# A change to a kernel

A Trainium2 kernel in raw Bass. Each change is traced through the code before it is run; then its result is given, and at the end why.

## The inputs

From the reference program:

~~~python
kernel_name = 'mk_seq_postln_d1_jaxref_r4_386a6e'
_drawn_inputs = setup_inputs
def setup_inputs(seed: int=0):
    np.random.seed(seed)
    _w = jnp.asarray
    def _L0_attn_setup():
        import jax, jax.numpy as jnp
        import numpy as np
        B, N, D = (2, 1024, 512)
        H, DH, W = (8, 128, 128)
        SCALE = 8.0
        def _l2norm(t):
            return t / jnp.maximum(jnp.linalg.norm(t, axis=-1, keepdims=True), 1e-12)
        key = jax.random.key(seed)
        ks = jax.random.split(key, 5)
        return {'x': jax.random.normal(ks[0], (B, N, D), jnp.float32), 'Wq': jax.random.normal(ks[1], (H * DH, D), jnp.float32) * 0.02, 'Wkv': jax.random.normal(ks[2], (2 * H * DH, D), jnp.float32) * 0.02, 'q_scale': jnp.ones((DH,), jnp.float32), 'k_scale': jnp.ones((DH,), jnp.float32), 'Wg': jax.random.normal(ks[3], (H, D), jnp.float32) * 0.02, 'bg': jnp.zeros((H,), jnp.float32), 'Wo': jax.random.normal(ks[4], (D, H * DH), jnp.float32) * 0.02}
    _L0_attn_in = _L0_attn_setup()
    def _L0_ffn_setup():
        import jax, jax.numpy as jnp
        import numpy as np
        B, S, DIM = (2, 512, 512)
        INTER = 256
        E = 8
        K = 2
        N_SHARED = 1
        ROUTE_SCALE = 1.0
        key = jax.random.key(seed)
        ks = jax.random.split(key, 8)
        s_in = 1.0 / np.sqrt(DIM)
        s_hid = 1.0 / np.sqrt(INTER)
        return {'x': jax.random.normal(ks[0], (B, S, DIM), dtype=jnp.float32), 'gate_w': jax.random.normal(ks[1], (E, DIM), dtype=jnp.float32) * s_in, 'w1': jax.random.normal(ks[2], (E, INTER, DIM), dtype=jnp.float32) * s_in, 'w2': jax.random.normal(ks[3], (E, DIM, INTER), dtype=jnp.float32) * s_hid, 'w3': jax.random.normal(ks[4], (E, INTER, DIM), dtype=jnp.float32) * s_in, 'ws1': jax.random.normal(ks[5], (N_SHARED * INTER, DIM), dtype=jnp.float32) * s_in, 'ws2': jax.random.normal(ks[6], (DIM, N_SHARED * INTER), dtype=jnp.float32) * s_hid, 'ws3': jax.random.normal(ks[7], (N_SHARED * INTER, DIM), dtype=jnp.float32) * s_in}
    _L0_ffn_in = _L0_ffn_setup()
    _d = {'L0_attn_x': _L0_attn_in['x'], 'L0_attn_Wq': _L0_attn_in['Wq'], 'L0_attn_Wkv': _L0_attn_in['Wkv'], 'L0_attn_q_scale': _L0_attn_in['q_scale'], 'L0_attn_k_scale': _L0_attn_in['k_scale'], 'L0_attn_Wg': _L0_attn_in['Wg'], 'L0_attn_bg': _L0_attn_in['bg'], 'L0_attn_Wo': _L0_attn_in['Wo'], 'L0_ffn_gate_w': _L0_ffn_in['gate_w'], 'L0_ffn_w1': _L0_ffn_in['w1'], 'L0_ffn_w2': _L0_ffn_in['w2'], 'L0_ffn_w3': _L0_ffn_in['w3'], 'L0_ffn_ws1': _L0_ffn_in['ws1'], 'L0_ffn_ws2': _L0_ffn_in['ws2'], 'L0_ffn_ws3': _L0_ffn_in['ws3']}
    _x0 = _d['L0_attn_x']
    _d['L0_attn_x'] = jax.random.normal(jax.random.fold_in(jax.random.key(seed), 1), (4, 1024, 512), dtype=_x0.dtype)
    del _x0
    return _d
def setup_inputs(seed=0):
    import zlib
    import numpy as np
    out = dict(_drawn_inputs(seed))
    spreads = {'L0_attn_q_scale': (1.0, 0.6), 'L0_attn_k_scale': (1.0, 0.6), 'L0_attn_bg': (0.0, 0.8)}
    factors = {'L0_attn_Wq': 2.705, 'L0_attn_Wg': 5.837}
    for name, (base, spread) in spreads.items():
        noise = np.random.default_rng([zlib.crc32(name.encode()), seed]).standard_normal(out[name].shape)
        drawn = base * np.exp(spread * noise) if base else spread * noise
        out[name] = jnp.asarray(drawn.astype(out[name].dtype))
    for name, factor in factors.items():
        out[name] = (out[name] * factor).astype(out[name].dtype)
    return out
~~~

## The kernel

This version passes the check below. Parts that the changes do not touch are left out, as marked.

~~~python
from contextlib import ExitStack
import concourse.bass as bass
from concourse import mybir
ALU = mybir.AluOpType
ACT = mybir.ActivationFunctionType
F32 = mybir.dt.float32
F32R = mybir.dt.float32r
BF16 = mybir.dt.bfloat16
U32 = mybir.dt.uint32
I32 = mybir.dt.int32
AX_X = mybir.AxisListType.X
P = 128
D = 512
# ... lines 14 to 16 left out
NT = T // P
BLOCKS = 8
E = 8
I = 256
IC = I // P
EPS = 1e-5
BIG = 1e38
GRP = 512
HPG = GRP // P
NX = (2 * T + E * (P - 1)) // P
# ... lines 27 to 31 left out
NQ = NX + NT
# ... lines 33 to 36 left out
def block_kernel(nc, x, xT, wqkvT, woT, wo, wgT, bg, qs, ks, gateT, w13T, w2T, out):
    x2_d = nc.dram_tensor("x2_d", [T, D], F32, kind="Internal").ap()
    slot_d = nc.dram_tensor("slot_d", [SLOTS, 2], F32, kind="Internal").ap()
    eo_d = nc.dram_tensor("eo_d", [2 * T + 4 * P, D], F32, kind="Internal").ap()
    zero_d = nc.dram_tensor("zero_d", [P, D], F32, kind="Internal").ap()
    with ExitStack() as ctx:
        def sem(name):
            return ctx.enter_context(nc.semaphore(name))
        def sbuf(stack, name, shape, dt=F32):
            return stack.enter_context(nc.sbuf_tensor(name, shape, dt))
        bank = [ctx.enter_context(nc.psum_tensor(f"bank{i}", [P, GRP], F32)) for i in range(8)]
        psA, psS, psT, psO, psY = bank[0:2], bank[2:4], bank[4:6], bank[6], bank[7]
        ident = sbuf(ctx, "ident", [P, P])
        rstd = sbuf(ctx, "rstd", [P, 1])
        nhalf = sbuf(ctx, "nhalf", [P, HPG])
        bn6 = sbuf(ctx, "bn6", [P, 6])
# ... lines 53 to 136 left out
        ga = sbuf(s3, "ga", [P, 4, 2, D])
        gb = sbuf(s3, "gb", [P, 4, 2, D])
        oo = sbuf(s3, "oo", [P, 2, 2, D])
        mv2 = sbuf(s3, "mv2", [P, 2, 2, 2])
        rs2 = sbuf(s3, "rs2", [P, 2, 2])
# ... lines 142 to 256 left out
        w13_in = [sem(f"w13_in{i}") for i in range(E)]
        f_hi = sem("f_hi")
        f_lo = sem("f_lo")
        sh_lo = sem("sh_lo")
        sh2_in = sem("sh2_in")
        sh2_hi = sem("sh2_hi")
        sh2_lo = sem("sh2_lo")
        w2_in = [sem(f"w2_in{i}") for i in range(2)]
        w2_hi = sem("w2_hi")
        w2_lo = sem("w2_lo")
        gt_lo = sem("gt_lo")
        bx_in = [sem(f"bx_in{i}") for i in range(5)]
        bxg_in = [sem(f"bxg_in{i}") for i in range(4)]
        idxc_s = sem("idxc_s")
        dstc_s = sem("dstc_s")
        tx_s = sem("tx_s")
        bx_hi = sem("bx_hi")
        bx_lo = sem("bx_lo")
        h_s = sem("h_s")
        sil_s = sem("sil_s")
        g_s = sem("g_s")
        tg_s = sem("tg_s")
        gt_s = sem("gt_s")
        eo_s = sem("eo_s")
        res_s2 = sem("res_s2")
        wres_s = sem("wres_s")
        eo_out = [sem(f"eo_out{i}") for i in range(4)]
        exo_out = [sem(f"exo_out{i}") for i in range(4)]
        g_in = [sem(f"g_in{i}") for i in range(4)]
        zero_in = sem("zero_in")
# ... lines 287 to 292 stand in the diff
        frs = sem("frs")
        fnm = sem("fnm")
        o_s = sem("o_s")
        o_out = [sem(f"o_out{i}") for i in range(2)]
        turns = {e.engine: sem(f"turns{n}") for n, e in enumerate((nc.sync, nc.gpsimd, nc.vector, nc.tensor))}
        block = ctx.enter_context(nc.Block())
        PROJ = ["q0", "k0", "q1", "k1", "v0", "v1", "v2"]
        QKV_COLS = {"q0": 0, "k0": H * P, "q1": GRP, "k1": H * P + GRP, "v0": 2 * H * P, "v1": 2 * H * P + GRP,
                    "v2": 2 * H * P + GRP + GRP // 2}
        QKV_WIDTH = {"v1": GRP // 2, "v2": GRP // 2 + H + E}
        PROJ_QK = ["q0", "k0", "q1", "k1"]
        W_LOADS = ["q0", "k0", "q1", "k1", "v0", "v1"]
        def projected(s, name):
            return 7 * s + PROJ.index(name) + 1
        NW = 8
        FIRST_BANK = {"q0": bank[0], "k0": bank[1], "q1": bank[2], "k1": bank[3], "v0": bank[4], "v1": bank[5], "v2": psY}
        def in_steps(eng, step):
            for s in range(3 * G):
                step(s, s % G, group=((s - 4) // G if s >= 4 else None))
            with eng.Fori(3, NG) as i:
                for j in range(G):
                    step(G * i + j, j, middle=True, group=i - 2)
        def routed(g, k):
            return 2 + RS * g + k
        def settled(eng):
            eng.sem_inc(turns[eng.engine], 1)
        def stages(s, middle):
            return (middle or s < NT), (middle or 1 <= s <= NT), (middle or s >= 2)
        def kind(q):
            return None if q < 0 or q >= NQ else "ex" if S1 <= q < S1 + NX else "sh"
        def row(q, q0):
            return q - S1 if kind(q0) == "ex" else q if q0 < S1 else q - NX
        def interior(q):
            return S1 + 4 <= q < S1 + NX - 4
        def taken(q, q0):
            return (res_s2 if kind(q0) == "sh" else wres_s), row(q, q0) + 1
        def stored(q, q0):
            return (eo_out if kind(q0) == "sh" else exo_out)[q0 % 4], 4 * (row(q, q0) - q0 % 4) + 16
        def result(q0):
            return eo[:, q0 % 4, :] if q0 % 4 < 2 else eo_b[:, q0 % 4 - 2, :]
        def place(q0):
            return (q0 + 2) % 4 if kind(q0) == "ex" else row(q0, q0) % 5
        def rows_of(q0):
            b = place(q0)
            return bx[:, b, :] if b < 4 else bx2[:, b - 4, :]
        def landed(q, q0):
            if kind(q0) == "ex":
                return bxg_in[place(q0)], 4 * (row(q, q0) - q0 % 4) + 16
            return bx_in[place(q0)], 16 * (row(q, q0) // 5 + 1)
        def place_free(q, q0):
            if kind(q0) == "ex" and q0 >= S1 + 4:
                return tx_s, q - 3
            before = max(p for p in range(q0) if place(p) == place(q0))
            return tx_s, before + 1
        def tile_steps(eng, step):
            for q in range(3, S1 + 8):
                step(q, q)
            with eng.Fori((S1 + 8) // 4, (S1 + NX - 4) // 4) as i:
                for k in range(4):
                    step(4 * i + k, S1 + 8 + k)
            for q in range(S1 + NX - 4, NQ + 1):
                step(q, q)
        PAIRS = NT // 2
        FIRST = S1 + NX
# ... lines 357 to 362 stand in the diff
        assert sorted(ORDER) == list(range(PAIRS))
        assert all(c < EARLY or at >= 2 * c + 2 - S1 for c, at in zip(ORDER, AT))
        AFTER = range(PAIRS, PAIRS + 2)
        def pair_at(q0):
            return AT.index(q0 - FIRST) if q0 - FIRST in AT else None
        def z_of(n):
            c = ORDER[n]
            return ga[:, n % 4, :, :] if c < EARLY else zs[:, 2 * c - S1:2 * c - S1 + 2, :]
        def lates(n):
            return sum(1 for c in ORDER[:n + 1] if c >= EARLY)
        @block.sync
        def _(sp):
            sp.dma_start(xt[:, 0, :, :], xT[:, 0:P].rearrange("(c p) n -> p c n", p=P)).then_inc(xt_in[0], 16)
            for n in range(6):
                c0 = [0, H * P, GRP, H * P + GRP, 2 * H * P, 2 * H * P + GRP][n]
                sp.dma_start(stage[n], wqkvT[:, c0:c0 + GRP].rearrange("(c p) n -> p c n", p=P)).then_inc(w_in[n], 16)
                if n == 3:
                    sp.dma_start(wo_n[:, :, :], wo.rearrange("(c p) k -> p c k", p=P)).then_inc(wo_n_in, 16)
            def weights(e):
                src = w13T[e, :, :].rearrange("(c p) n -> p c n", p=P)
                sp.dma_start(w13_f[e][:, :, :], src).then_inc(w13_in[e], 16)
            def load(q, q0):
                sp.dma_start(rows_of(q0), x2_d[row(q, q0) * P:(row(q, q0) + 1) * P, :]).then_inc(bx_in[place(q0)], 16)
            def store_rows(w, par):
                sp.wait_ge(x2_s, w + 1)
                settled(sp)
                for dst in (x2_d, eo_d):
                    sp.dma_start(dst[bass.ds(w * P, P), :], xr[:, par, 0:D]).then_inc(x2_out[par], 16)
                sp.dma_start(eo_d[bass.ds(w * P + T, P), :], zero_d).then_inc(zero_out, 16)
            def step(s, j, middle=False, group=None):
# ... lines 393 to 427 left out
            for q in range(3):
                load(q, q)
            weights(0)
            sp.wait_ge(sim_s, 4 * NT)
            sp.dma_start(sh2_raw[:, :, :], w2T[E, :, :].rearrange("(c p) n -> p c n", p=P)).then_inc(sh2_in, 16)
            load(3, 3)
            store_rows(NT - 2, 0)
            weights(1)
            weights(2)
            weights(3)
            store_rows(NT - 1, 1)
            sp.wait_ge(wo_s, 2 * NT)
            load(4, 4)
            def load_second(q, q0):
                b = q0 % 2
                if q0 >= S1 + 2:
                    sp.wait_ge(w2_lo, row(q, q0) - 1)
                    settled(sp)
                e = nc.values_load(expert_of[0:1, bass.ds(row(q, q0), 1)], engines=[mybir.EngineType.SP], min_val=0,
                                   max_val=E - 1, skip_runtime_bounds_check_because="it is a count cut off at E - 1")
                sp.dma_start(w2_raw[:, b, :, :],
                             w2T[bass.ds(e, 1), :, :].rearrange("a (c p) n -> p (a c) n", p=P)).then_inc(w2_in[b], 16)
            def load_pair(n):
                b, c = n % 4, ORDER[n]
                if n >= 4:
                    sp.wait_ge(o_s, 2 * (n - 4) + 2)
                for dst, src in ((ga, eo_d), (gb, eo_d[T:2 * T, :])):
                    sp.dma_start(dst[:, b, :, :],
                                 src[c * 2 * P:(c + 1) * 2 * P, :].rearrange("(t p) n -> p t n", p=P))\
                      .then_inc(g_in[b], 16)
# ... lines 458 to 464 stand in the diff
                    store_pair(n - 2)
                if n + 2 < PAIRS:
                    load_pair(n + 2)
            def step(q, q0):
                par = q0 % 2
                if q0 + 1 == S1:
                    sp.wait_ge(experts_s, 1)
                if kind(q0 + 1) == "ex":
                    load_second(q + 1, q0 + 1)
                for k in ((5, 6) if q0 == 3 else (q0 + 3,)):
                    if kind(k) == "sh":
                        sp.wait_ge(*place_free(k, k))
                        load(k, k)
                if 3 <= q0 < E - 1:
                    weights(q0 + 1)
                if q0 == FIRST + 2:
                    for i in range(4):
                        sp.wait_ge(exo_out[i], 16 * NX // 4)
                    sp.wait_ge(h_s, FIRST)
                    load_pair(0)
                    load_pair(1)
                if pair_at(q0) is not None:
                    combine(pair_at(q0))
            tile_steps(sp, step)
            for n in AFTER:
                combine(n)
            for q in o_out:
                sp.wait_ge(q, 16 * NT // 2)
        @block.gpsimd
        def _(pool):
            def split_x(s, par, first=False):
# ... lines 496 to 501 left out
                pool.tensor_tensor(xl[:, par, :, :], xt[:, par, :, :], xh[:, par, :, :].bitcast(F32), ALU.subtract)\
# ... lines 503 to 508 left out
            pool.memset(nhalf[:, :], -0.5).then_inc(consts, 1)
# ... lines 510 to 564 left out
            def next_ids(g):
                pool.wait_ge(scat, 32 * G * (g + 1))
                settled(pool)
                pool.tensor_scalar(rec[:, :, :, 0], rec[:, :, :, 0], float(G * P), None, ALU.add).then_inc(rec_id, 1)
            def power(n, first=False):
# ... lines 570 to 572 left out
                pool.tensor_tensor(rnorm[:, :], ssmax[:, :], nhalf[:, :], ALU.pow).then_inc(rn_s, 1)
            def normalise(u, g):
                pool.wait_ge(gs_s, 2 * u + g + 1)
                pool.wait_ge(exp_s, 2 * u + g + 1)
                pool.tensor_tensor(pp[:, g * HPG:(g + 1) * HPG, :], pp[:, g * HPG:(g + 1) * HPG, :],
                                   gs[:, g * HPG:(g + 1) * HPG].unsqueeze(2).to_broadcast([P, HPG, 2 * P]),
                                   ALU.mult).then_inc(pn_s, 1)
            def row_power(w):
                pool.wait_ge(ve_s, w + 1)
                pool.tensor_tensor(rstd[:, :], vareps[:, :], nhalf[:, 0:1], ALU.pow).then_inc(rstd_s, 1)
# ... lines 583 to 607 left out
            pool.tensor_tensor(sh13l[:, :, :], sh_raw[:, :, :], sh13h[:, :, :].bitcast(F32), ALU.subtract).then_inc(sh_lo, 1)
# ... lines 609 to 618 left out
                pool.wait_ge(scat, 16 * NSC)
                pool.indirect_dma_start(out=slot_t[0:NX, :], out_offset=None, in_=slot_d.rearrange("(r c) a -> r (c a)", c=P),
                                        in_offset=bass.IndirectOffsetOnAxis(blk_u[0:NX, 0:1], 0)).then_inc(tok_in, 16)
            def gather(q, q0):
                b = place(q0)
                pool.wait_ge(*place_free(q, q0))
                settled(pool)
                pool.tensor_copy(idxc[:, b, :], idx_u[:, bass.ds(row(q, q0), 1)]).then_inc(idxc_s, 1)
                pool.wait_ge(idxc_s, row(q, q0) + 1)
                settled(pool)
                pool.indirect_dma_start(out=bx[:, b, :], out_offset=None, in_=x2_d,
                                        in_offset=bass.IndirectOffsetOnAxis(idxc[:, b, :], 0)).then_inc(bxg_in[b], 16)
            def scatter_results(q, q0):
                if q0 >= S1 + 4:
                    pool.wait_ge(*stored(q - 4, q0 - 4))
                    settled(pool)
                pool.tensor_copy(dstc[:, q0 % 4, :], dst_u[:, bass.ds(row(q, q0), 1)]).then_inc(dstc_s, 1)
                pool.wait_ge(*taken(q, q0))
                settled(pool)
                pool.wait_ge(dstc_s, row(q, q0) + 1)
                settled(pool)
                if q0 == S1:
                    pool.wait_ge(zero_out, 16 * (NT + 4))
                    for i in eo_out:
                        pool.wait_ge(i, 16 * S1 // 4)
                pool.indirect_dma_start(out=eo_d, out_offset=bass.IndirectOffsetOnAxis(dstc[:, q0 % 4, :], 0),
                                        in_=result(q0), in_offset=None, compute_op=ALU.add).then_inc(exo_out[q0 % 4], 16)
            def z_store(k, k0):
                if k0 == 0:
                    for i in x2_out:
# ... lines 649 to 654 stand in the diff
                pool.tensor_tensor(ga[:, b, :, :], ga[:, b, :, :], gb[:, b, :, :], ALU.add).then_inc(gab_s, 1)
            def pair_power(n):
                b = n % 2
                pool.wait_ge(fmv, 2 * n + 2)
                if n >= 2:
                    pool.wait_ge(o_s, 2 * n - 2)
                pool.tensor_scalar(rs2[:, b, :], mv2[:, b, :, 1], EPS, None, ALU.add).then_inc(fve, 1)
                pool.tensor_scalar(nm2[:, b, :], mv2[:, b, :, 0], -1.0, None, ALU.mult).then_inc(fve, 1)
                pool.wait_ge(fve, 2 * n + 2)
                pool.tensor_tensor(rs2[:, b, :], rs2[:, b, :], nhalf[:, 0:2], ALU.pow).then_inc(frs, 1)
                pool.wait_ge(frs, n + 1)
                pool.tensor_tensor(nm2[:, b, :], nm2[:, b, :], rs2[:, b, :], ALU.mult).then_inc(fnm, 1)
            def step(q, q0):
                if kind(q0 + 3) == "ex":
                    if q0 + 3 == S1:
                        pool.wait_ge(idx_s, 1)
                        for i in x2_out:
                            pool.wait_ge(i, 32 * NT // 2)
                    gather(q + 3, q0 + 3)
                for k in ((0, 1) if q0 == 3 else (q0 - 2,)):
                    if k < S1:
                        z_store(k, k)
                if q0 == 6:
                    slot_table()
                if kind(q0 - 1) == "ex":
                    scatter_results(q - 1, q0 - 1)
                if q0 == FIRST + 2:
                    add_pair(0)
                if pair_at(q0) is not None:
# ... lines 684 to 690 stand in the diff
            act.dma_start(wgs[:, 0, :, :], wgT.rearrange("(c p) n -> p c n", p=P)).then_inc(wg_in, 16)
            act.dma_start(wgs[:, 1, :, :], gateT.rearrange("(c p) n -> p c n", p=P)).then_inc(wg_in, 16)
            act.dma_start(bgb[:, :], bg.partition_broadcast(P)).then_inc(small_in, 16)
            act.dma_start(qks[:, :], qs.rearrange("(p a) -> p a", a=1)).then_inc(small_in, 16)
            act.dma_start(ksc[:, :], ks.rearrange("(p a) -> p a", a=1)).then_inc(small_in, 16)
            def weight_high(n):
                if n < 6:
                    act.wait_ge(w_in[n], 16)
                    c0 = QKV_COLS[W_LOADS[n]]
                    act.activation(wh[:, :, c0:c0 + GRP], stage[n], ACT.Copy).then_inc(w_hi, 1)
                else:
                    c = slice((n - 6) * HPG, (n - 5) * HPG)
                    act.wait_ge(wo_in[n - 6], 16)
                    act.activation(woh[:, c, 0:D], wo_raw[:, c, 0:D], ACT.Copy).then_inc(w_hi, 1)
            weight_high(0)
            act.wait_ge(wg_in, 32)
            act.activation(wh[:, :, 3 * H * P:3 * H * P + H], wgs[:, 0, :, :], ACT.Copy)
            weight_high(1)
            weight_high(2)
            def weight_hi(e, chunks=slice(0, DC)):
                act.wait_ge(w13_in[e], 16)
                act.activation(w13h[:, e, chunks, :], w13_f[e][:, chunks, :], ACT.Copy).then_inc(f_hi, 1)
            def split_b(q, q0):
                par = q0 % 2
                act.wait_ge(tx_s, q + 1)
                if q0 >= 2:
                    act.wait_ge(h_s, q - 1)
                act.activation(bh[:, par, :, :], bank[par][:, :], ACT.Copy).then_inc(bx_hi, 1)
            def squares(s, j, n, first=False):
                act.wait_ge(proj, projected(s, PROJ_QK[j]))
# ... lines 721 to 824 left out
            def turned(q, q0):
                par = q0 % 2
                act.wait_ge(tg_s, q + 1)
                if q0 >= 2:
                    act.wait_ge(eo_s, q - 1)
                act.activation(gTh[:, par, :, :], bank[4 + par][:, 0:I], ACT.Copy).then_inc(gt_s, 1)
            def silu(q, q0):
# ... lines 832 to 835 left out
                act.activation(gg[:, par, :], bank[2 + par][:, 0:I], ACT.Silu).then_inc(sil_s, 1)
            def second_hi(q, q0):
                par = q0 % 2
                act.wait_ge(w2_in[par], 8 * (row(q, q0) - par) + 16)
                if q0 >= S1 + 2:
                    act.wait_ge(eo_s, q - 1)
                act.activation(w2h[:, par, :, :], w2_raw[:, par, :, :], ACT.Copy).then_inc(w2_hi, 1)
            def take_shared(q, q0):
                act.wait_ge(eo_s, q + 1)
# ... lines 845 to 847 left out
                act.activation(dst, bank[6 + q0 % 2][:, :], ACT.Copy).then_inc(res_s2, 1)
# ... lines 849 to 855 left out
            act.wait_ge(proj, 7 * NT)
            act.wait_ge(x_lo, NT + 1)
            act.activation(sh13h[:, :, :], sh_raw[:, :, :], ACT.Copy).then_inc(f_hi, 1)
            heads_T(u, 1, u % 2, True)
            route_exp(NG - 2)
            split_b(0, 0)
            exps(u, 0)
            split_b(1, 1)
            exps(u, 1)
            p_T(u, 0, False)
            o_high(u, 0, False)
            p_T(u, 1, False)
            o_high(u, 1, False)
            silu(0, 0)
            silu(1, 1)
            split_b(2, 2)
            shared_second()
            turned(0, 0)
            split_b(3, 3)
            turned(1, 1)
            silu(2, 2)
            route_exp(NG - 1)
            take_shared(0, 0)
            take_shared(1, 1)
            def normalise(n):
                act.wait_ge(fnm, n + 1)
                for k in range(2):
                    if n >= 2:
                        act.wait_ge(o_out[n % 2], 32 * (n // 2))
# ... lines 885 to 891 stand in the diff
                if q0 + 1 < NQ:
                    split_b(q + 1, q0 + 1)
                turned(q - 1, q0 - 1)
                if kind(q0) == "ex":
                    second_hi(q, q0)
                if 0 <= q0 - HIGH_AT < E:
                    weight_hi(q0 - HIGH_AT)
                if q0 < NQ:
                    silu(q, q0)
                if kind(q0 - 1) == "ex":
                    act.wait_ge(eo_s, q)
# ... lines 903 to 909 stand in the diff
            tile_steps(act, step)
            for n in AFTER:
                combine(n)
        @block.tensor
        def _(pe):
            def turn_tokens(q, q0):
                par = q0 % 2
                pe.wait_ge(*landed(q, q0))
                if q0 >= 2:
                    pe.wait_ge(bx_lo, q - 1)
                for c in range(DC):
                    mm = pe.transpose(bank[par][:, c * P:(c + 1) * P], rows_of(q0)[:, c * P:(c + 1) * P], ident[:, :])
                mm.then_inc(tx_s, 1)
            def expert_at(j):
                settled(pe)
                return nc.values_load(expert_of[0:1, bass.ds(j, 1)], engines=[mybir.EngineType.PE], min_val=0,
                                      max_val=E - 1, skip_runtime_bounds_check_because="it is a count cut off at E - 1")
            def hidden(q, q0, e=None, chunks=range(DC)):
                par = q0 % 2
                pe.wait_ge(bx_lo, q + 1)
                if q0 >= 2:
                    pe.wait_ge(g_s, q - 1)
                if q0 == 0:
                    pe.wait_ge(sh_lo, 1)
                if q0 == S1:
                    pe.wait_ge(f_lo, E)
                if kind(q0) == "ex":
                    hi, lo = (w[:, bass.ds(e, 1), :, :].rearrange("p a c n -> p (a c) n") for w in (w13h, w13l))
                else:
                    hi, lo = sh13h[:, :, :], sh13l[:, :, :]
                for c in chunks:
                    for k, (a, b) in enumerate(((bh, hi), (bh, lo), (bl, hi))):
                        mm = pe.matmul(bank[2 + par][:, :], a[:, par, c, :], b[:, c, :], start=(c == 0 and k == 0),
# ... lines 943 to 945 left out
            def turn_g(q, q0):
# ... lines 947 to 950 left out
                for m in range(IC):
                    mm = pe.transpose(bank[4 + par][:, m * P:(m + 1) * P], gg[:, par, m * P:(m + 1) * P], ident[:, :])
                mm.then_inc(tg_s, 1)
            def expert_out(q, q0):
# ... lines 955 to 960 left out
                if kind(q0) == "ex":
# ... lines 962 to 965 left out
                for m in range(IC):
                    for k, (a, b) in enumerate(((gTh, hi), (gTh, lo), (gTl, hi))):
                        mm = pe.matmul(bank[6 + par][:, :], a[:, par, m, :], b[:, m, :], start=(m == 0 and k == 0),
                                       stop=(m == IC - 1 and k == 2))
                mm.then_inc(eo_s, 1)
# ... lines 971 to 1175 left out
            def step(q, q0):
                if q0 == SLOT_Q:
# ... lines 1178 to 1180 left out
                    for n in range(2):
                        pe.transpose(bank[4 + q0 % 2][:, I + n * NX:I + (n + 1) * NX], rows[:, :, n], ident[0:NX, 0:NX])\
                          .then_inc(tok_turned, 1)
                if q0 + 1 < NQ:
# ... lines 1185 to 1187 left out
                e = expert_at(row(q, q0)) if kind(q0) == "ex" else None
                turn_g(q - 1, q0 - 1)
                if q0 < NQ:
                    hidden(q, q0, e)
                if q0 == 3:
                    pe.wait_ge(gt_lo, 2)
                    count_choices(NG - 1, bank[4 + q0 % 2][:, I:GRP])
# ... lines 1195 to 1197 left out
        def _(dve):
            dve.memset(vv[:, 1, :, :], 0.0).then_inc(kv_clear, 1)
            def weight_low(n):
# ... lines 1201 to 1206 left out
                dve.tensor_tensor(lo, raw, hi.bitcast(F32), ALU.subtract).then_inc(w_lo, 1)
            weight_low(0)
            dve.wait_ge(gate_sum, 1)
            dve.scalar_tensor_tensor(out=wgs[:, 1, :, :], in0=psO[:, 0:E].unsqueeze(1).to_broadcast([P, DC, E]),
                                     scalar=-1.0 / D, in1=wgs[:, 1, :, :], op0=ALU.mult, op1=ALU.add)\
# ... lines 1212 to 1215 left out
            dve.scalar_tensor_tensor(out=qks[:, :], in0=qks[:, :], scalar=-8.0, in1=ksc[:, :],
                                     op0=ALU.mult, op1=ALU.mult).then_inc(qks_s, 1)
            def weight_lo(e, half):
                c = slice(half * DC // 2, (half + 1) * DC // 2)
                dve.wait_ge(f_hi, e + 2)
                ins = dve.tensor_tensor(w13l[:, e, c, :], w13_f[e][:, c, :], w13h[:, e, c, :].bitcast(F32), ALU.subtract)
                if half == 1:
                    ins.then_inc(f_lo, 1)
            def split_b(q, q0):
                par = q0 % 2
                dve.wait_ge(bx_hi, q + 1)
                dve.tensor_tensor(bl[:, par, :, :].rearrange("p c n -> p (c n)"), bank[par][:, :],
                                  bh[:, par, :, :].rearrange("p c n -> p (c n)").bitcast(F32), ALU.subtract)\
                   .then_inc(bx_lo, 1)
            def sums(s, j, first=False):
# ... lines 1231 to 1234 left out
                dve.tensor_reduce(ssum[:, :], sq[:, :].rearrange("p (h d) -> p h d", d=P), AX_X, ALU.add)\
# ... lines 1236 to 1240 left out
            def scale(s, j, attn_on):
# ... lines 1242 to 1246 left out
                dve.tensor_tensor(qkn[:, j, :].rearrange("p (h d) -> p h d", d=P),
                                  b[:, :].rearrange("p (h d) -> p h d", d=P),
                                  rnorm[:, :].unsqueeze(2).to_broadcast([P, HPG, P]), ALU.mult).then_inc(scaled, 1)
            def heads_low(u, g, upar, first):
# ... lines 1251 to 1256 left out
                dve.scalar_tensor_tensor(out=qTl[:, heads, :].rearrange("p h d -> p (h d)"), in0=psT[0][:, :],
                                         scalar=qks[:, 0:1], in1=qTh[:, heads, :].rearrange("p h d -> p (h d)").bitcast(F32),
                                         op0=ALU.mult, op1=ALU.subtract).then_inc(trev, 1)
                dve.wait_ge(qk_hi, 4 * u + 2 * g + 2)
                dve.tensor_tensor(kTl[:, upar, heads, :].rearrange("p h d -> p (h d)"), psT[1][:, :],
                                  kTh[:, upar, heads, :].rearrange("p h d -> p (h d)").bitcast(F32), ALU.subtract)\
                   .then_inc(trev, 1)
            def mask_max(u, g, upar, first, banks=range(2)):
                for b in banks:
# ... lines 1266 to 1270 left out
                    for hh in range(2):
                        h = g * HPG + 2 * b + hh
                        dve.tensor_tensor_reduce(
                            pp[:, h, :], psS[b][:, hh * 2 * P:(hh + 1) * 2 * P],
                            mask[:, 1 - upar:3 - upar, :].rearrange("p k j -> p (k j)"), 1.0, 3e38, ALU.add, ALU.min,
                            neg_mx[:, h:h + 1]).then_inc(masked, 1)
            def gate_scale(u, g, first):
# ... lines 1278 to 1281 left out
                dve.scalar_tensor_tensor(out=gden[:, c], in0=ez[:, c], scalar=1.0, in1=esum[:, c],
                                         op0=ALU.add, op1=ALU.mult).then_inc(gden_s, 1)
# ... lines 1284 to 1287 left out
            def o_low(u, g):
                dve.wait_ge(o_hi, 2 * u + g + 1)
                dve.tensor_tensor(ol[:, g * HPG:(g + 1) * HPG, :].rearrange("p h d -> p (h d)"), psO[:, :],
                                  oh[:, g * HPG:(g + 1) * HPG, :].rearrange("p h d -> p (h d)").bitcast(F32),
                                  ALU.subtract).then_inc(o_lo, 1)
            def add_gate(s, par, first=False, early=False):
# ... lines 1294 to 1296 left out
                dve.tensor_tensor(zb[:, :], psY[:, GRP // 2:GRP // 2 + H], bgb[:, :], ALU.add)
# ... lines 1298 to 1300 left out
            def gate_low():
                dve.wait_ge(wg_split, 1)
                for n, cols in enumerate((slice(3 * H * P, 3 * H * P + H), slice(3 * H * P + H, NCOL))):
                    ins = dve.tensor_tensor(wl[:, :, cols], wgs[:, n, :, :], wh[:, :, cols].bitcast(F32), ALU.subtract)
# ... lines 1305 to 1320 left out
            def layernorm_stats(src, n, bn, m, v, prev):
                dve.bn_stats(bn6[:, :], src).then_inc(bn, 1)
                dve.wait_ge(bn, n + 1)
                settled(dve)
                dve.bn_aggr(mv[:, :], bn6[:, :]).then_inc(m, 1)
# ... lines 1326 to 1328 left out
                dve.tensor_scalar(vareps[:, :], mv[:, 1:2], EPS, None, ALU.add).then_inc(v, 1)
            def add_rows(w, par, half):
                if half == 0:
# ... lines 1332 to 1334 left out
                    dve.tensor_tensor(xr[:, par, D // 2:DG], psA[1][:, 0:DG - D // 2], xr[:, par, D // 2:DG], ALU.add)\
                       .then_inc(res_s, 1)
                else:
                    dve.wait_ge(wo_s, 2 * w + 2)
                    dve.tensor_tensor(xr[:, par, 0:D // 2], psY[:, 0:D // 2], xr[:, par, 0:D // 2], ALU.add)\
# ... lines 1340 to 1343 left out
            def finish_rows(w, par, t):
                dve.wait_ge(rstd_s, w + 1)
                dve.tensor_scalar(xr[:, par, :], xr[:, par, :], mv[:, 0:1], rstd[:, 0:1], ALU.subtract, ALU.mult)\
# ... lines 1347 to 1357 left out
            def route_shift(g, n):
                dve.wait_ge(lg_read, G * g + G)
                chained(dve.tensor_reduce(r_m[:, :], logits[:, :, :], AX_X, ALU.max), g - 1, n)
                chained(dve.tensor_tensor(shifted[:, :, :], logits[:, :, :], per_tile(r_m[:, :]), ALU.subtract), g - 1, n + 1)
            def route_choose(g, first=False, last=False):
# ... lines 1363 to 1368 left out
                chained(dve.tensor_reduce(r_m[:, :], scores_e[:, :, :], AX_X, ALU.add), g, 1)
                chained(dve.reciprocal(r_m[:, :], r_m[:, :]), g, 2)
                chained(dve.tensor_tensor(scores_e[:, :, :], scores_e[:, :, :], per_tile(r_m[:, :]), ALU.mult), g, 3)
                for k, (src, chosen) in enumerate(((scores_e, first_e), (left, second_e))):
# ... lines 1373 to 1375 left out
                    chained(dve.tensor_tensor(work[:, :, :], work[:, :, :], per_expert(rev[:, :]), ALU.mult), g, n + 2)
# ... lines 1377 to 1379 left out
                    if k == 0:
                        chained(dve.scalar_tensor_tensor(out=left[:, :, :], in0=chosen[:, :, :], scalar=-2.0,
                                                         in1=scores_e[:, :, :], op0=ALU.mult, op1=ALU.add), g, 9)
                chained(dve.tensor_tensor(both_e[:, :, :], first_e[:, :, :], second_e[:, :, :], ALU.add), g, 15)
            def route_rank(g, count, n):
                dve.wait_ge(counts, n)
                chained(dve.tensor_tensor(rank[:, :, :], count[:, 0:G * E].rearrange("p (t e) -> p t e", e=E),
                                          per_expert(carry[:, :]), ALU.add), g, 16)
                chained(dve.tensor_tensor(carry[:, :], count[:, G * E:G * E + E], carry[:, :], ALU.add), g, 17)
            def route_slots(g, n=20, dst=slot_u):
                for k, chosen in enumerate((first_e, second_e)):
                    chained(dve.tensor_tensor(work[:, :, :], rank[:, :, :], chosen[:, :, :], ALU.mult), g, n + 2 * k)
                    chained(dve.tensor_reduce(slot_w4[:, k, :], work[:, :, :], AX_X, ALU.add), g, n + 1 + 2 * k)
                chained(dve.tensor_copy(dst[:, :, :], slot_w4[:, :, :]), g, n + 4)
            def step(s, j, middle=False, group=None):
# ... lines 1395 to 1433 left out
                if u_first:
                    dve.wait_ge(wog_hi, 1)
                    dve.tensor_tensor(wol[:, :, D:DG], psO[:, 0:H * E].rearrange("p (h e) -> p h e", e=E),
                                      woh[:, :, D:DG].bitcast(F32), ALU.subtract).then_inc(wog_lo, 1)
# ... lines 1438 to 1450 left out
            def set_mask(s, i, first=False):
                if not first:
                    dve.wait_ge(masked, 8 * (s - 1))
                dve.tensor_scalar(mask[:, 2, :], mask[:, 0, :], flag[:, bass.ds(i, 1)], None, ALU.add)\
# ... lines 1455 to 1457 left out
            def gate_hidden(q, q0):
                par = q0 % 2
                dve.wait_ge(sil_s, q + 1)
                dve.tensor_tensor(gg[:, par, :], bank[2 + par][:, I:2 * I], gg[:, par, :], ALU.mult).then_inc(g_s, 1)
            def turned_low(q, q0):
# ... lines 1463 to 1466 left out
                if q0 >= 2:
                    dve.wait_ge(eo_s, q - 1)
                dve.tensor_tensor(gTl[:, par, :, :].rearrange("p c n -> p (c n)"), bank[4 + par][:, 0:I],
                                  gTh[:, par, :, :].rearrange("p c n -> p (c n)").bitcast(F32), ALU.subtract)\
                   .then_inc(gt_lo, 1)
            def second_low(q, q0):
                par = q0 % 2
                dve.wait_ge(w2_hi, row(q, q0) + 1)
                dve.tensor_tensor(w2l[:, par, :, :], w2_raw[:, par, :, :], w2h[:, par, :, :].bitcast(F32), ALU.subtract)\
# ... lines 1476 to 1496 left out
            dve.tensor_tensor(sh2l[:, :, :], sh2_raw[:, :, :], sh2h[:, :, :].bitcast(F32), ALU.subtract).then_inc(sh2_lo, 1)
# ... lines 1498 to 1514 left out
            def place_blocks():
                dve.wait_ge(b_const, 4)
                then(dve.tensor_tensor(small[:, 0, :], carry[:, :], e_base[:, :], ALU.subtract))
                then(dve.tensor_scalar(small_i[:, 0, :], small[:, 0, :], float(P - 1), None, ALU.add))
                then(dve.tensor_scalar(small_i[:, 1, :], small_i[:, 0, :], 7, None, ALU.arith_shift_right))
                then(dve.tensor_copy(small[:, 1, :], small_i[:, 1, :]))
                then(dve.tensor_tensor_scan(small[:, 2, :], ones_e[:, :], small[:, 1, :], 0.0, ALU.mult, ALU.add))
                then(dve.tensor_scalar(small[:, 3, :], small[:, 1, :], -1.0, float(T // P), ALU.mult, ALU.add))
                then(dve.tensor_scalar(small[:, 4, :], small[:, 2, :], jp[:, 0:1], None, ALU.is_le))
                then(dve.tensor_tensor(small[:, 5, :], small[:, 4, :], small[:, 3, :], ALU.mult))
                then(dve.tensor_reduce(blk_f[:, 0:1], small[:, 5, :], AX_X, ALU.add))
                then(dve.tensor_tensor(blk_f[:, 1:2], blk_f[:, 0:1], jp[:, 0:1], ALU.add))
                dve.tensor_copy(blk_u[:, 0:1], blk_f[:, 1:2]).then_inc(blk_s, 1)
            def place_experts():
                then(dve.tensor_tensor(jx[:, :, :], jx[:, :, :], small[:, 2, :].unsqueeze(1).to_broadcast([P, NX, E]),
                                       ALU.is_ge))
                then(dve.tensor_reduce(slot_f[:, 0, :], jx[:, :, :], AX_X, ALU.add))
                dve.tensor_scalar(expert_of[:, :], slot_f[:, 0, :], float(E - 1), None, ALU.min).then_inc(experts_s, 1)
            def slot_contents():
                b = bank[4 + SLOT_Q % 2]
                dve.wait_ge(experts_s, 1)
                dve.wait_ge(tok_turned, 2)
                then(dve.tensor_copy(slot_f[:, 0, :], b[:, I:I + NX]))
                then(dve.tensor_copy(slot_w[:, :], b[:, I + NX:I + 2 * NX]))
                then(dve.scalar_tensor_tensor(out=slot_f[:, 1, :], in0=slot_f[:, 0, :], scalar=float(2 * T),
                                              in1=jp128[:, :], op0=ALU.is_ge, op1=ALU.mult))
                then(dve.tensor_tensor(slot_f[:, 1, :], slot_f[:, 0, :], slot_f[:, 1, :], ALU.add))
                then(dve.tensor_copy(dst_u[:, :], slot_f[:, 1, :]))
                then(dve.tensor_scalar(slot_f[:, 1, :], slot_f[:, 0, :], float(T), float(T), ALU.is_ge, ALU.mult))
                then(dve.tensor_tensor(slot_f[:, 0, :], slot_f[:, 0, :], slot_f[:, 1, :], ALU.subtract))
                dve.tensor_scalar(idx_u[:, :], slot_f[:, 0, :], float(T - 1), None, ALU.min).then_inc(idx_s, 1)
            def total(n):
                b = n % 2
                z = z_of(n)
                dve.wait_ge(gab_s, n + 1)
                if ORDER[n] >= EARLY:
                    dve.wait_ge(res_s2, 2 * ORDER[n] + 2)
                    dve.tensor_tensor(z, z, ga[:, n % 4, :, :], ALU.add).then_inc(y_s, 1)
                    dve.wait_ge(y_s, lates(n))
                if n >= 2:
                    dve.wait_ge(fnm, n - 1)
                for k in range(2):
                    m = 2 * n + k
                    if m > 0:
                        dve.wait_ge(fmv, m)
# ... lines 1560 to 1567 stand in the diff
                    slot_contents()
                if q0 + 1 < NQ:
                    split_b(q + 1, q0 + 1)
                turned_low(q - 1, q0 - 1)
                if 0 <= q0 - LOW_AT < E:
                    weight_lo(q0 - LOW_AT, 0)
                if q0 == 3:
                    route_rank(NG - 1, bank[4 + q0 % 2][:, I:], NG)
                    route_slots(NG - 1, 18, slot_last)
                if q0 < NQ:
                    gate_hidden(q, q0)
                if q0 == 4:
                    place_blocks()
                if q0 == 5:
                    place_experts()
                if 0 <= q0 - LOW_AT < E:
                    weight_lo(q0 - LOW_AT, 1)
                if kind(q0) == "ex":
# ... lines 1586 to 1591 stand in the diff
_INS = ["x", "xT", "wqkvT", "woT", "wo", "wgT", "bg", "qs", "ks", "gateT", "w13T", "w2T"]
def kernel(**inputs):
    import numpy as _np
    import concourse.bacc as _bacc
    from concourse import mybir as _mybir
    from concourse.bass_utils import run_bass_kernel_spmd as _run
    a = {k: _np.asarray(v) for k, v in inputs.items()}
    x = a["L0_attn_x"].reshape(T, D)
    w13 = _np.concatenate([_np.concatenate([a["L0_ffn_w1"], a["L0_ffn_w3"]], axis=1),
                           _np.concatenate([a["L0_ffn_ws1"], a["L0_ffn_ws3"]], axis=0)[None]], axis=0)
    w2 = _np.concatenate([a["L0_ffn_w2"], a["L0_ffn_ws2"][None]], axis=0)
    laid = {
        "x": x,
        "xT": _np.pad(x.T, ((0, 0), (0, P))),
        "wqkvT": _np.concatenate([a["L0_attn_Wq"], a["L0_attn_Wkv"]], axis=0).T,
        "woT": a["L0_attn_Wo"].T,
        "wo": a["L0_attn_Wo"],
        "wgT": a["L0_attn_Wg"].T,
        "bg": a["L0_attn_bg"],
        "qs": a["L0_attn_q_scale"],
        "ks": a["L0_attn_k_scale"],
        "gateT": a["L0_ffn_gate_w"].T,
        "w13T": w13.transpose(0, 2, 1),
        "w2T": w2.transpose(0, 2, 1),
    }
    nc = _bacc.Bacc("TRN2", target_bir_lowering=False, num_devices=1, dynamic_dma_scratch_size=4096)
    arrays, args = {}, []
    for name in _INS:
        arr = _np.ascontiguousarray(laid[name])
        arrays[f"in_{name}"] = arr
        args.append(nc.dram_tensor(f"in_{name}", arr.shape, _mybir.dt.from_np(arr.dtype), kind="ExternalInput").ap())
    out = nc.dram_tensor("out_0", (T, D), F32, kind="ExternalOutput").ap()
# ... lines 1624 to 1626 left out
~~~

## The check

Each version is built for the chip and then run in the instruction-level simulator with its race detector on. The run must end, and the outputs must be finite and agree with the reference within bounds. A version can fail by a data race, a semaphore race, a deadlock, NaN or inf, wrong values, a read of memory that it has not written, or a refusal by the build. The simulator fills memory that was never written with NaN and refuses most reads of bytes that still belong to an earlier tile.

## Change 1, to the kernel above

~~~diff
--- before.py
+++ after.py
@@ -287,6 +287,7 @@
         zero_out = sem("zero_out")
         gab_s = sem("gab_s")
         y_s = sem("y_s")
+        last_s = sem("last_s")
         fbn = sem("fbn")
         fmv = sem("fmv")
         fve = sem("fve")
@@ -357,6 +358,7 @@
         SLOT_Q = S1 - 3
         LOW_AT = 4
         HIGH_AT = 3
+        LAST = PAIRS - 1
         EARLY = S1 // 2
         ORDER = [6, 0, 7, 1, 8, 9, 2, 10, 3, 11, 4, 12, 5, 13, 14, 15]
         AT = [3, 4, 5, 6, 7, 8, 10, 11, 12, 13, 14, 15, 16, 17, 18, 20]
@@ -458,7 +460,7 @@
             def store_pair(n):
                 c = ORDER[n]
                 for k in range(2):
-                    sp.wait_ge(o_s, 2 * n + k + 1)
+                    sp.wait_ge(*((last_s, k + 1) if n == LAST else (o_s, 2 * n + k + 1)))
                     sp.dma_start(out[(2 * c + k) * P:(2 * c + k + 1) * P, :], oo[:, n % 2, k, :]).then_inc(o_out[n % 2], 16)
             def combine(n):
                 if 2 <= n:
@@ -649,6 +651,10 @@
                         pool.wait_ge(i, 32 * NT // 2)
                 pool.wait_ge(*taken(k, k0))
                 pool.dma_start(eo_d[k * P:(k + 1) * P, :], result(k0), accum_op=ALU.add).then_inc(eo_out[k0 % 4], 16)
+            def tile_power(k):
+                r = rs2[:, LAST % 2, k:k + 1]
+                pool.wait_ge(fve, 2 * LAST + k + 1)
+                pool.tensor_tensor(r, r, nhalf[:, 0:1], ALU.pow).then_inc(frs, 1)
             def add_pair(n):
                 b = n % 4
                 pool.wait_ge(g_in[b], 32 * (n // 4) + 32)
@@ -684,7 +690,10 @@
                     n = pair_at(q0)
                     if n + 1 < PAIRS:
                         add_pair(n + 1)
-                    pair_power(n)
+                    if n < LAST:
+                        pair_power(n)
+                if q0 >= NQ - 1:
+                    tile_power(q0 - NQ + 1)
             tile_steps(pool, step)
         @block.scalar
         def _(act):
@@ -885,7 +894,7 @@
                     act.activation(oo[:, n % 2, k, :], z_of(n)[:, k, :], ACT.Identity, bias=nm2[:, n % 2, k:k + 1],
                                    scale=rs2[:, n % 2, k:k + 1]).then_inc(o_s, 1)
             def combine(n):
-                if 1 <= n <= PAIRS:
+                if 1 <= n <= LAST:
                     normalise(n - 1)
             def step(q, q0):
                 par = q0 % 2
@@ -903,7 +912,7 @@
                     act.wait_ge(*stored(q - 5, q0 - 5))
                     act.activation(result(q0 - 1), bank[6 + 1 - par][:, :], ACT.Copy,
                                    scale=slot_w[:, bass.ds(row(q - 1, q0 - 1), 1)]).then_inc(wres_s, 1)
-                if kind(q0 - 1) == "sh":
+                if kind(q0 - 1) == "sh" and q0 - 1 < NQ - 2:
                     take_shared(q - 1, q0 - 1)
                 if pair_at(q0) is not None:
                     combine(pair_at(q0))
@@ -1560,8 +1569,28 @@
                     dve.bn_stats(bn6[:, :], z[:, k, :]).then_inc(fbn, 1)
                     dve.wait_ge(fbn, m + 1)
                     dve.bn_aggr(mv2[:, b, k, :], bn6[:, :]).then_inc(fmv, 1)
+            def finish_tile(k):
+                z, b = z_of(LAST)[:, k, :], LAST % 2
+                dve.wait_ge(gab_s, LAST + 1)
+                dve.wait_ge(eo_s, NQ - 1 + k)
+                dve.tensor_tensor(z, bank[6 + (NQ + k) % 2][:, :], ga[:, LAST % 4, k, :], ALU.add).then_inc(y_s, 1)
+                dve.wait_ge(y_s, lates(LAST) + k)
+                if k == 0:
+                    dve.wait_ge(fnm, LAST)
+                m = 2 * LAST + k
+                dve.wait_ge(fmv, m)
+                dve.bn_stats(bn6[:, :], z).then_inc(fbn, 1)
+                dve.wait_ge(fbn, m + 1)
+                dve.bn_aggr(mv2[:, b, k, :], bn6[:, :]).then_inc(fmv, 1)
+                dve.wait_ge(fmv, m + 1)
+                dve.tensor_scalar(rs2[:, b, k:k + 1], mv2[:, b, k, 1:2], EPS, None, ALU.add).then_inc(fve, 1)
+                dve.wait_ge(frs, LAST + 1 + k)
+                if k == 0:
+                    dve.wait_ge(o_out[b], 32 * (LAST // 2))
+                dve.tensor_scalar(oo[:, b, k, :], z, mv2[:, b, k, 0:1], rs2[:, b, k:k + 1], ALU.subtract, ALU.mult)\
+                   .then_inc(last_s, 1)
             def combine(n):
-                if n < PAIRS:
+                if n < LAST:
                     total(n)
             def step(q, q0):
                 if q0 == SLOT_Q:
@@ -1586,6 +1615,8 @@
                     second_low(q, q0)
                 if pair_at(q0) is not None:
                     combine(pair_at(q0))
+                if q0 >= NQ - 1:
+                    finish_tile(q0 - NQ + 1)
             tile_steps(dve, step)
             for n in AFTER:
                 combine(n)
~~~

### Trace

1. The diff, hunk by hunk.
 - A new semaphore `last_s`, and `LAST = PAIRS - 1`.
 - SP `store_pair`: the last pair waits on `last_s` instead of `o_s`.
 - Pool: new `tile_power(k)` on `rs2[:, LAST % 2, k:k+1]`, using `fve` and `frs`. `pair_power` runs only for n < LAST, and `tile_power` runs at q0 >= NQ-1.
 - ACT: `combine` stops at LAST, so `normalise(LAST)` goes. `take_shared` is dropped for the last two tiles, which removes two `res_s2` increments.
 - DVE: `finish_tile(k)` touches a bank of 6/7, `ga`, `zs`, `bn6`, `mv2`, `rs2`, `oo`, and `gab_s`, `eo_s`, `y_s`, `fnm`, `fbn`, `fmv`, `fve`, `frs`, `o_out`, `last_s`. `total` runs only for n < LAST.

2. Constants. `ORDER` has 16 entries, so PAIRS = 16, NT = 32 and LAST = 15. The assertion for c = 15 at 20 needs 20 >= 32 - S1, so S1 >= 12. The last `AT` must lie at or below NQ = NX + 32, so S1 + NX + 20 <= NX + 32 and S1 <= 12. Hence S1 = 12. The printed NX formula gives 9208 // 128 = 71, but `tile_steps` would then skip steps 76 to 78. Lines 27 to 31 are left out and may round NX. With NX = 72, FIRST = 84, NQ = 104 and the ranges join. The checks below depend only on offsets from NQ, so the numbers use 104.

3. Does `finish_tile` name the right tile and bank? Pair 15 has c = 15, rows 30 and 31, so tiles 102 and 103. For k = 0 the wait is `eo_s` >= 103, reached once tile 102 is written. The bank is 6 + 104 % 2 = 6, and `expert_out` writes `bank[6 + par]` = 6 for tile 102. For k = 1 the wait is 104 and the bank is 7, matching tile 103. With NX = 71 both parities flip together. The destination is `zs[:, 18:20]` through `z_of(15)`. This closes.

4. Who still needs the two missing `res_s2` increments? `total` reads at most 2*14+2 = 30 for c = 14. `take_shared` still covers rows 0 to 29, so `res_s2` reaches 30. `z_store` needs at most 12. The bank-free wait of `expert_out` is in left-out lines. A two-bank ring needs tile 103 to wait for tile 101, which is row 29 and count 30. No printed wait needs 31 or 32.

5. Can a bank be hit by two engines? At DVE step 103 bank 6 is read after `eo_s` >= 103, and no later tile uses bank 6. PE may write tile 103 in bank 7, and ACT's last copy, tile 101, reads bank 7. Different banks do not collide under the Trainium skill's PSUM page. For k = 1, `eo_s` >= 104 ends the writes to bank 7, and ACT no longer reads it.

6. `ga` and `gab_s`. Pool calls `add_pair(15)` at pair 14, q0 = 84+18 = 102, before its own step 103. That needs `load_pair(15)` from SP's `combine(13)` at q0 = 101, which waits for `o_s` >= 24, pair 11. ACT normalises pair 11 in `combine(12)` at q0 = 100. So `gab_s` reaches 16 without help from `finish_tile`.

7. Counts on DVE. Late pairs number 10, so after `total(14)` `y_s` = 9. k = 0 makes 10 and waits 10; k = 1 makes 11 and waits 11. `fmv` and `fbn` are 30. k = 0 waits 30, raises `fbn` to 31 and waits 31, raises `fmv` to 31 and waits 31; k = 1 does the same with 31 and 32. `bn6` is therefore never overwritten before its aggregation has finished.

8. `fve` and `frs` now have increments from two engines each side of the handoff. Pool gives `fve` 2 per pair, 30 after pair 14; DVE adds the 31st. Could DVE's increment satisfy `pair_power(14)`'s wait for 30 early? `dve.wait_ge(fnm, LAST)` needs `fnm` = 15, which `pair_power(14)` issues only after passing both its `fve` and `frs` waits. So DVE's increment comes later. `tile_power` waits for 31 and 32, makes `frs` 16 and 17, and DVE waits for 16 and 17. The counts agree. Only Pool increments `frs`.

9. The replaced `pair_power(15)` had waited `o_s` >= 28 before overwriting `rs2[:, 1, :]`, which ACT's `normalise(13)` reads as `scale`. `finish_tile` has no `o_s` wait, and its `o_out` wait comes after the write to `rs2`. Is ACT's read ordered before that write? `fnm` >= 15 only carries `o_s` >= 26. However, ACT runs `normalise(13)` in `combine(14)` at the end of step 102, and `silu(103, 103)` in step 103. DVE step 103 runs `gate_hidden(103, 103)`, with `dve.wait_ge(sil_s, q + 1)` = 104, before `finish_tile(0)`. ScalarE is strict FIFO per the Trainium skill's TensorE page, though issue order alone is not proof of completion. This kernel also relies on a later increment for an earlier instruction in `weight_lo`, where half 0 carries none; that is same-engine DVE evidence only. A second chain goes further: SP's `store_pair(13)` waits on `o_s` 28, but DVE waits for that store too late to help. The access therefore hangs on ACT's in-order completion. The PSUM page describes ScalarE queues as strict FIFO with engine-attached updates firing at completion, so a completed `silu(103)` implies the earlier activation has finished reading. The ordering holds on that ground.

10. `mv2[:, 1, k]` was last read by Pool for pair 13. `fnm` >= 15 is past that. Pair 14 uses index 0, and `nm2` is not touched.

11. `oo[:, 1, k]`. Pairs 1, 3, ..., 13 give 7 x 32 = 224 on `o_out[1]`, and DVE waits 32 * 7 = 224. The only later DMAs on that semaphore wait on `last_s`, so no later increment can fill it in. At the end both reach 8 x 32 = 256, which SP waits for.

12. Deadlock at DVE step 103? DVE needs `store_pair(13)`, in SP's `combine(15)` at q0 = 104. SP step 103 has nothing to block it, and `store_pair(13)` needs `o_s` 28 from ACT step 102. DVE also needs PE's `expert_out(102)` in step 103, whose DVE input `turned_low(102)` precedes `finish_tile`. Pool's `tile_power(0)` waits only for `fve` 31. At step 104 `turned_low(103)` again precedes `finish_tile(1)`. ACT `normalise(14)` runs in `combine(15)`, raises `o_s` to 30 and feeds `store_pair(14)`; `store_pair(15)` follows on `last_s` 1 and 2. No cycle appears.

13. Values and legality. `tensor_tensor` takes one PSUM and one SBUF input, fp32. `mv2[:, b, k, 0:1]` and `rs2[:, b, k:k+1]` are [P, 1] scalars of one dtype. (z - mean) * (var + EPS)^-0.5 equals the former activation with bias -mean*rstd. Pool `pow` on [P, 1] has the form used in `row_power`. `zs` 18 and 19 are now written directly by DVE as bank plus `ga`, the same sum. One more semaphore is needed; the total is not fully printed.

14. Weighing. The riskiest access is DVE's write of `rs2[:, 1, 0]` against `normalise(13)`, closed by `dve.wait_ge(sil_s, q + 1)` in `gate_hidden`. The left-out free wait in `expert_out` and the semaphore total leave some doubt. The forecast is a pass.

Verdict before the run: it passes the check (chance of passing: 86 in 100).

### Result

The version passed the check.

## Why change 1 passed

A near version failed with a semaphore race:

~~~text
SemaphoreRace: DVE (I-9089) increments semaphore 240:o_s from 30 to 31 and is not ordered after SP (I-586)'s wait for it >= 29, which can be met by Activation (I-2896) (incremented it to 29) and also by this update: on hardware the wait may pass after either.
~~~

From that version to this one:

~~~diff
--- before.py
+++ after.py
@@ -288,4 +288,5 @@
         gab_s = sem("gab_s")
         y_s = sem("y_s")
+        last_s = sem("last_s")
         fbn = sem("fbn")
         fmv = sem("fmv")
@@ -460,5 +461,5 @@
                 c = ORDER[n]
                 for k in range(2):
-                    sp.wait_ge(o_s, 2 * n + k + 1)
+                    sp.wait_ge(*((last_s, k + 1) if n == LAST else (o_s, 2 * n + k + 1)))
                     sp.dma_start(out[(2 * c + k) * P:(2 * c + k + 1) * P, :], oo[:, n % 2, k, :]).then_inc(o_out[n % 2], 16)
             def combine(n):
@@ -1588,5 +1589,5 @@
                     dve.wait_ge(o_out[b], 32 * (LAST // 2))
                 dve.tensor_scalar(oo[:, b, k, :], z, mv2[:, b, k, 0:1], rs2[:, b, k:k + 1], ALU.subtract, ALU.mult)\
-                   .then_inc(o_s, 1)
+                   .then_inc(last_s, 1)
             def combine(n):
                 if n < LAST:
~~~

The easiest place to break is the handover of the output signal from ACT to DVE. ACT's `normalise(n)` raises `o_s` up to 30 for pairs 0 to 14, and DVE's `finish_tile` produces pair 15. SP's `store_pair(14)` waits for 29 and 30. For k = 0, DVE's last wait before its write of `oo` is `dve.wait_ge(o_out[b], 32 * (LAST // 2))`, that is 224 on `o_out[1]`. That proves the stores of the odd pairs through pair 13 and says nothing about SP's waits for pair 14 or ACT's `normalise(14)`.

In the near version the final `tensor_scalar` raised `o_s`. The message names it: DVE's update from 30 to 31 is not ordered after SP's wait for 29. With `o_s` at 28, a DVE increment could make 29, and SP would store `oo[:, 0, 0, :]` before ACT wrote it; that consequence was not run.

Here DVE ends with `.then_inc(last_s, 1)`, and SP uses `(last_s, k + 1) if n == LAST`. Only ACT now raises `o_s`, and only DVE raises `last_s`, to 1 and 2. The rule behind the message: an increment that another engine's wait does not count, but that could meet it, must be ordered after that wait, or after the increments that the wait counted.

On a chip. No chip run of this version is shown, and a pass in the simulator leaves that open.

The trace in hindsight. The forecast was right. Step 12 used `last_s` 1 and 2 for `store_pair(15)`, but no step asked whether DVE raising `o_s` could meet `store_pair(14)`'s wait, so the risk that the near version shows was never tested. Step 8 asked that question only for `fve`, and correctly closed it with `fnm` = 15.

Step 8 is false in "`fve` and `frs` now have increments from two engines each side": DVE and Pool raise `fve`, while Pool alone raises `frs`, as its own last sentence says.

Steps 2, 4 and 13 leaned on left-out lines: the rounding of NX, the bank-free wait in `expert_out`, the semaphore total. The pass settles those for the checker, and finds no race on `rs2` from step 9.

To carry over. When the last item of a pipeline moves to another engine, check whether its increment of the old semaphore is ordered, for every wait still pending for the first engine's counts, after that wait or after the increments that it counts; if it is ordered after neither, that wait can be met by either engine's increment.
